# A change to a kernel

A Trainium2 kernel in raw Bass. Each change is traced through the code before it is run; then its result is given, and at the end why.

## The inputs

The reference program's inputs, by name, type and shape:

~~~text
x: float32 [4, 512, 128]
ctx_1024: float32 [4, 154, 128]
mask_BxSxS2_bk1: bool [4, 512, 154]
L0_ffn_w1: float32 [512, 128]
L0_ffn_conv_w: float32 [512, 1, 3]
L0_ffn_conv_b: float32 [512]
L0_ffn_w2: float32 [128, 512]
L1_xattn_Wq: float32 [128, 128]
L1_xattn_bq: float32 [128]
L1_xattn_Wk: float32 [128, 128]
L1_xattn_bk: float32 [128]
L1_xattn_Wv: float32 [128, 128]
L1_xattn_bv: float32 [128]
L1_xattn_Wo: float32 [128, 128]
L1_xattn_bo: float32 [128]
L1_ffn_centroids: float32 [8, 128]
L1_ffn_Wp: float32 [128, 128]
L1_ffn_bp: float32 [128]
L1_ffn_W1: float32 [8, 128, 512]
L1_ffn_b1: float32 [8, 512]
L1_ffn_W2: float32 [8, 512, 128]
L1_ffn_b2: float32 [8, 128]
~~~

## The kernel

This version passes the check below. Parts that the changes do not touch are left out, as marked.

~~~python
from contextlib import ExitStack
import numpy as np
import concourse.bass as bass
from concourse import mybir
F32 = mybir.dt.float32
F16 = mybir.dt.float16
U8 = mybir.dt.uint8
U32 = mybir.dt.uint32
ALU = mybir.AluOpType
ACT = mybir.ActivationFunctionType
AX_X = mybir.AxisListType.X
P = 128
BATCH, SEQ, D = 4, 512, 128
KEYS = 154
HEADS, HD = 16, 8
GROUPS, PER_GROUP = 4, 4
TILES = SEQ // P
REST = KEYS - P
QUAD = 32
HIDDEN = 512
CH = HIDDEN // P
EXPERTS = 8
ROUND = 12582912.0
W1_SCALE = 256.0
MASKED = -10000.0
LN_EPS = 1e-5
RING = 16
PAIRS = (CH + 1) * GROUPS // 2
I32 = mybir.dt.int32
RSQRT_GUESS = 1597463007
NEWTON = 3
LN_STEPS = 3 + 3 * NEWTON
CENTROID_STEPS = 7 + 3 * NEWTON
DISTANCE_STEPS = 18 + 2 + 3 * NEWTON
RANK_STEPS = DISTANCE_STEPS + 2 + 3 * NEWTON + 2 + 2 * TILES
ROUTE_STEPS = RANK_STEPS + 10
MAX_HEADS = ((0, 3), (3, 3), (6, 3), (9, 3), (12, 2), (14, 2))
EXPERT_STEPS = {"max0_0": (1, 0), "max0_1": (1, 0), "max0_3": (1, 0), "max0_4": (1, 0), "max0_6": (1, 0),
                "max0_7": (0, 1), "max0_9": (0, 1), "shift0": (0, 1), "bias": (0, 1), "quant": (5, 4), "conv": (7, 5),
                "hq": (3, 4), "norm2": (4, 3), "query1": (2, 2), "max1_0": (1, 0), "max1_1": (0, 1), "max1_3": (1, 0),
                "max1_4": (0, 1), "max1_6": (1, 0), "max1_7": (0, 1), "max1_9": (1, 0), "shift1": (0, 1),
                "exp1": (0, 2), "out1": (1, 0), "copied1": (1, 0), "norm3": (0, 4)}
HIDDEN_STEPS, OUTPUT_STEPS = {}, {}
for _kind, _steps in enumerate((HIDDEN_STEPS, OUTPUT_STEPS)):
    _at = 0
    for _name, _n in EXPERT_STEPS.items():
        _steps[_name] = range(_at, _at + _n[_kind])
        _at += _n[_kind]
    assert _at == EXPERTS * (CH, TILES)[_kind]
EXPERT_ADDS = {name: range(e, e + 1) for e, name in
               enumerate(("quant", "steps", "conv", "hq", "norm2", "shift1", "exp1", "norm3"))}
LATE = 3
class Signal:
    def __init__(self, sem, per, first=0):
        self.sem, self.per, self.first = sem, per, first
    def at(self, b, k):
        return b * self.per + (k + self.first)
def build(nc, x, ctxt, ctx_km, mask_tm, mask_t, w1t, conv_w, conv_b, w2t, wq_t, bq, wk_t, bk_col, wv_t, kv_bias_in,
          wo_t, bo, cent, wp, wpt, bp, bp_col, moe_w1, moe_b1, moe_w2, moe_b2, ident_in, blocks_in, iota_in, out):
    with ExitStack() as ctx:
        def sb(name, shape, dt=F32):
            return ctx.enter_context(nc.sbuf_tensor(name, shape, dt))
        def sem(name):
            return ctx.enter_context(nc.semaphore(name))
        def sig(name, per, first=0):
            return Signal(sem(name), per, first)
# ... lines 67 to 69 left out
        ones = sb("ones", [P, P])
        head_blocks = sb("head_blocks", [P, HEADS])
        iota8 = sb("iota8", [P, EXPERTS])
# ... lines 73 to 75 left out
        abs_sums = sb("abs_sums", [P, 2])
        w_mean = sb("w_mean", [P, 2])
# ... lines 78 to 88 left out
        kv_bias = sb("kv_bias", [P, 2, 2 * D])
# ... lines 90 to 113 left out
        v_main = [sb(f"v_main{l}", [P, HEADS, QUAD]) for l in range(2)]
        v_rest = [sb(f"v_rest{l}", [P, HEADS, QUAD]) for l in range(2)]
        kv1 = sb("kv1", [P, 2, 2 * D])
# ... lines 117 to 124 left out
        o_t = sb("o_t", [P, GROUPS, SEQ])
# ... lines 126 to 157 left out
        hq = sb("hq", [P, TILES, HIDDEN], F16)
# ... lines 159 to 175 left out
        ps = ctx.enter_context(nc.psum_tensor("ps", [P, 8 * 512], F32))
        def bank(i, n=1):
            return ps[:, 512 * i:512 * (i + n)]
        def bank16(i):
            return bank(i).bitcast(F16)
        s_const = sem("s_const_loaded")
        s_bit_w = sem("s_bitnet_weights_loaded")
        s_proj_w = sem("s_projection_weights_loaded")
# ... lines 184 to 190 left out
        s_wsum = sem("s_weight_sums")
        s_bit = sem("s_bitnet_weights")
# ... lines 193 to 208 left out
        kv_mm = sig("kv_projected", 1)
        kv_out = sig("kv_biased", 1)
# ... lines 211 to 227 left out
        o_out = [sig(f"weighted_values_copied{l}", GROUPS) for l in range(2)]
# ... lines 229 to 274 left out
        def wait(eng, signal, b, k):
            eng.wait_ge(signal.sem, signal.at(b, k))
        block = ctx.enter_context(nc.Block())
        @block.sync
        def _(sp):
            sp.sem_inc(stored.sem, 16)
            def load_batch(b):
                sp.dma_start(x_in[:], x[b].rearrange("(t p) d -> p t d", p=P)).then_inc(x_loaded.sem, 16)
                sp.dma_start(ctx_t[:], ctxt[b]).then_inc(ctx_loaded.sem, 16)
                sp.dma_start(ctx_k[:], ctx_km[b]).then_inc(ctx_loaded.sem, 16)
                sp.dma_start(m_tok8[:], mask_tm[b].rearrange("(t p) k -> p t k", p=P)).then_inc(mask_loaded.sem, 16)
                sp.dma_start(m_key8[:], mask_t[b]).then_inc(mask_loaded.sem, 16)
            load_batch(0)
            sp.dma_start(w1_raw, w1t).then_inc(s_bit_w, 16)
            sp.dma_start(w2_raw.rearrange("p (c d) -> p c d", c=CH), w2t.rearrange("(c p) d -> p c d", p=P)).then_inc(s_bit_w, 16)
            sp.dma_start(cw[:], conv_w.rearrange("(c p) k -> p c k", p=P)).then_inc(s_bit_w, 16)
            sp.dma_start(cb[:], conv_b).then_inc(s_bit_w, 16)
            sp.dma_start(ew1_raw.rearrange("p (e f) -> p e f", e=EXPERTS), moe_w1.rearrange("e d f -> d e f")).then_inc(s_exp_w1, 16)
            sp.dma_start(ew2[:], moe_w2.rearrange("e (c p) d -> p e c d", p=P)).then_inc(s_exp_rest, 16)
            sp.dma_start(eb1[:], moe_b1).then_inc(s_exp_rest, 16)
            sp.dma_start(eb2[:], moe_b2).then_inc(s_exp_rest, 16)
            def load_next(b):
                wait(sp, x1_out, b - 1, 1)
                load_batch(b)
            def store(m):
                wait(sp, y_used, m, 1 + TILES * EXPERTS)
                sp.dma_start(out[m].rearrange("(t p) d -> p t d", p=P), y_sum[:]).then_inc(stored.sem, 16)
            load_next(1)
            with sp.Fori(2, BATCH) as b:
                load_next(b)
                store(b - 2)
            store(BATCH - 2)
            store(BATCH - 1)
            sp.wait_ge(stored.sem, 16 * (BATCH + 1))
        @block.gpsimd
        def _(pool):
            for n, t in enumerate([*k_main, *k_rest]):
                nc.gpsimd.memset(t[:].rearrange("p a b -> p (a b)").bitcast(F32), 0.0).then_inc(s_pool_set, 1)
            pool.wait_ge(s_const, 48)
            pool.wait_ge(s_memset, 7)
            def square(m):
                wait(pool, z_out, m, 1)
                nc.gpsimd.tensor_tensor(z_sq[:], zc[:, :, 0:D], zc[:, :, 0:D], ALU.mult).then_inc(z_squared.sem, 1)
            def turn(b, experts):
                def blocks(l, k_t):
                    nc.gpsimd.tensor_tensor(k_blocks[l][:], k_t.unsqueeze(1).broadcast_to([P, HEADS, KEYS]),
                                            head_blocks[:].unsqueeze(2).broadcast_to([P, HEADS, KEYS]),
                                            ALU.mult).then_inc(kb_ready[l].sem, 1)
                def features(l, keys):
                    by_head = keys.rearrange("p c (h d) -> p c h d", d=HD)
                    nc.gpsimd.tensor_copy(k_feat[l][:, :, :, 0:HD], by_head).then_inc(kf_ready[l].sem, 1)
                    nc.gpsimd.tensor_copy(k_feat[l][:, :, :, HD:2 * HD], by_head).then_inc(kf_ready[l].sem, 1)
                    wait(pool, kf_ready[l], b, 1)
                    nc.gpsimd.tensor_tensor(k_feat[l][:, :, :, 2 * HD:3 * HD], by_head, k_feat[l][:, :, :, 0:HD],
                                            ALU.subtract).then_inc(kf_ready[l].sem, 1)
                wait(pool, ctx_loaded, b, 32)
                wait(pool, mask_loaded, b, 32)
                if not experts:
                    features(0, ctx_k[:])
                blocks(0, ctx_t[:, 0:KEYS])
                nc.gpsimd.tensor_copy(m_tok[:], m_tok8[:]).then_inc(masks.sem, 1)
                if experts:
                    features(0, ctx_k[:])
                nc.gpsimd.tensor_copy(m_key[:], m_key8[:]).then_inc(masks.sem, 1)
                wait(pool, k1t_out, b, 1)
                wait(pool, kv_out, b, 1)
                if experts:
                    square(b - 1)
                blocks(1, k1_t[:])
                features(1, kv1[:, :, 0:D])
                wait(pool, x2_out, b, TILES)
                nc.gpsimd.tensor_tensor(x2_bo[:], x2[:], bo_s[:].unsqueeze(1).broadcast_to([P, TILES, D]),
                                        ALU.add).then_inc(x2b_out.sem, 1)
            turn(0, False)
            with pool.Fori(1, BATCH) as b:
                turn(b, True)
            square(BATCH - 1)
        @block.scalar
        def _(act):
            act.dma_start(head_blocks[:], blocks_in).then_inc(s_const, 16)
            act.dma_start(ident[:], ident_in).then_inc(s_const, 16)
            act.dma_start(wkv_s[:, 0:D], wk_t).then_inc(s_kv_w, 16)
            act.dma_start(wkv_s[:, D:2 * D], wv_t).then_inc(s_kv_w, 16)
            act.dma_start(bk_s[:], bk_col).then_inc(s_kv_w, 16)
            act.dma_start(kv_bias[:], kv_bias_in).then_inc(s_kv_w, 16)
            act.dma_start(iota8[:], iota_in).then_inc(s_const, 16)
            act.dma_start(wq_s[:], wq_t).then_inc(s_proj_w, 16)
            act.dma_start(bq_s[:], bq.partition_broadcast(P)).then_inc(s_proj_w, 16)
            act.dma_start(wo_s[:], wo_t).then_inc(s_proj_w, 16)
            act.dma_start(bo_s[:], bo.partition_broadcast(P)).then_inc(s_proj_w, 16)
            act.dma_start(wp_c[:, 0:D], wp).then_inc(s_proj_w, 16)
            act.dma_start(wp_t, wpt).then_inc(s_proj_w, 16)
            act.dma_start(zc_bias[:, 0:D], bp.partition_broadcast(P)).then_inc(s_proj_w, 16)
            act.dma_start(bp_s[:], bp_col).then_inc(s_proj_w, 16)
            act.dma_start(cent_s[:], cent).then_inc(s_proj_w, 16)
            def normalised_transposed(m):
                wait(act, xn2_tr, m, 1)
                nc.scalar.activation(xn_t[:], bank(3), ACT.Copy).then_inc(xn2_out.sem, 1)
                nc.scalar.activation(x_hi[:], bank(3), ACT.Copy).then_inc(xn2_out.sem, 1)
            def weights_by_expert(m):
                wait(act, comb_tr, m, 1)
                nc.scalar.activation(comb_t[:], bank(4)[0:EXPERTS, :], ACT.Copy).then_inc(combt_out.sem, 1)
            def gelus(m, steps):
                for n in steps:
                    e, c = divmod(n, CH)
                    wait(act, h_mm, m, n + 1)
                    if e >= 2:
                        wait(act, y_mm, m, e - 1)
                    nc.scalar.activation(hidden[:, e % 2, c], bank(5), ACT.Gelu, bias=eb1[:, n:n + 1],
                                         scale=1.0 / W1_SCALE).then_inc(gelu.sem, 1)
            def bring_table(function):
                nc.scalar.activation(table[:], ones[:, 0:1], function)
            def k_operands(b, l):
                wait(act, kf_t[l], b, 1)
                src = bank16(4).rearrange("p (c g k) -> p c g k", c=2, g=GROUPS)
                if l == 0:
                    act.wait_ge(s_pool_set, 4)
                for j in range(PER_GROUP):
                    quad = slice(QUAD * j, QUAD * (j + 1))
                    nc.scalar.activation(k_main[l][quad, j::PER_GROUP, :], src[quad, 0],
                                         ACT.Copy).then_inc(k_ready[l].sem, 1)
                    nc.scalar.activation(k_rest[l][quad, :, quad], src[quad, 1, :, quad],
                                         ACT.Copy).then_inc(k_ready[l].sem, 1)
            def values(b, l, src):
                v_by_head = src.rearrange("p c (h d) -> p c h d", d=HD)
                nc.scalar.activation(v_main[l][:, :, 0:HD], v_by_head[:, 0], ACT.Copy).then_inc(v_ready[l].sem, 1)
                for j in range(PER_GROUP):
                    quad = slice(QUAD * j, QUAD * (j + 1))
                    nc.scalar.activation(v_rest[l][quad, j::PER_GROUP, 0:HD], v_by_head[quad, 1, j::PER_GROUP],
                                         ACT.Copy).then_inc(v_ready[l].sem, 1)
            def q_transposed(b, l):
                wait(act, qh_t[l], b, 1)
                nc.scalar.activation(q_hi_t[:], bank16(2 if l == 0 else 4)[:, 0:SEQ],
                                     ACT.Copy).then_inc(qh_out[l].sem, 1)
            def first_operands(b):
                wait(act, ctx_loaded, b, 32)
                k_operands(b, 0)
                q_transposed(b, 0)
                wait(act, kv_mm, b, 1)
                nc.scalar.activation(k1_t[:], bank(1)[:, 0:KEYS], ACT.Identity,
                                     bias=bk_s[:, 0:1]).then_inc(k1t_out.sem, 1)
                values(b, 0, ctx_k[:])
            def turn(b, experts, last=False):
                def experts_at(point, part=slice(None)):
                    if experts:
                        gelus(b - 1, HIDDEN_STEPS.get(point, range(0))[part])
                def attention(l):
                    wait(act, q_split[l], b, 1)
                    for part in (slice(0, HD), slice(2 * HD, 3 * HD)):
                        nc.scalar.activation(q_feat[:, :, :, part], q_hi[:].rearrange("p t (h d) -> p t h d", d=HD),
                                             ACT.Copy).then_inc(q_hi2[l].sem, 1)
                    def q_operand(t):
                        wait(act, qf_t[l], b, t + 1)
                        nc.scalar.activation(q_op[:, :, t * P:(t + 1) * P],
                                             bank16(4)[:, 0:SEQ].rearrange("p (g k) -> p g k", g=GROUPS),
                                             ACT.Copy).then_inc(q_out[l].sem, 1)
                    for t in range(TILES):
                        for p in range(3):
                            experts_at(f"max{l}_{3 * t + p}")
                            if p == 1 and t >= 1:
                                q_operand(t - 1)
                    bring_table(ACT.Exp)
                    q_operand(TILES - 1)
                    for k in range(PAIRS):
                        wait(act, s_key[l], b, k + 1)
                        if 2 * k + 1 >= RING:
                            wait(act, pv[l], b, (2 * k + 1 - RING) // 5 + 1)
                        slot = 2 * k % RING
                        nc.scalar.activation(probs[:, slot:slot + 2, :],
                                             bank(2 * (k % 2), 2).rearrange("p (c t) -> p c t", c=2),
                                             ACT.Exp).then_inc(exped[l].sem, 1)
                    if experts:
                        bring_table(ACT.Gelu)
# ... lines 448 to 475 left out
                for t in range(TILES):
                    wait(act, hq_whole, b, t + 1)
                    nc.scalar.activation(hq[:, t], h_whole[:, t], ACT.Identity,
                                         bias=minus_round[:, 0:1]).then_inc(hq_out.sem, 1)
                for t in range(TILES):
                    wait(act, hq_tr, b, t + 1)
                    nc.scalar.activation(hq_t[:, t].rearrange("p c k -> p (c k)"), bank16(4)[:, 0:HIDDEN],
                                         ACT.Copy).then_inc(hqt_out.sem, 1)
                experts_at("norm2")
                wait(act, kv_out, b, 1)
                values(b, 1, kv1[:, :, D:2 * D])
                wait(act, xn1_tr, b, 1)
# ... lines 488 to 508 left out
        def _(dve):
            def inverse_root(then, a, root, t):
                then(nc.vector.tensor_scalar(root.bitcast(I32), a.bitcast(I32), 1, None, ALU.logical_shift_right))
                then(nc.vector.tensor_scalar(root.bitcast(I32), root.bitcast(I32), -1, RSQRT_GUESS, ALU.mult, ALU.add))
                for _ in range(NEWTON):
                    then(nc.vector.tensor_tensor(t, root, root, ALU.mult))
                    then(nc.vector.scalar_tensor_tensor(out=t, in0=t, scalar=-0.5, in1=a, op0=ALU.mult, op1=ALU.mult))
                    then(nc.vector.scalar_tensor_tensor(out=root, in0=t, scalar=1.5, in1=root, op0=ALU.add,
                                                        op1=ALU.mult))
            for l in range(2):
                nc.vector.memset(k_feat[l][:].rearrange("p c h f -> p (c h f)").bitcast(F32), 0.0).then_inc(s_wabs, 1)
                nc.vector.memset(v_main[l][:], 0.0).then_inc(s_wabs, 1)
                nc.vector.memset(v_rest[l][:], 0.0).then_inc(s_wabs, 1)
            nc.vector.memset(q_feat[:].rearrange("p t h f -> p (t h f)").bitcast(F32), 0.0).then_inc(s_wabs, 1)
            nc.vector.memset(ones[:], 1.0).then_inc(s_wabs, 1)
            nc.vector.memset(h_pad[:, :, 0:SEQ + 2:SEQ + 1], 0.0).then_inc(s_wabs, 1)
            dve.wait_ge(s_wabs, 9)
            for l in range(2):
                shift_part = slice(3 * HD, 3 * HD + 2)
                nc.vector.memset(k_feat[l][:, 0, :, shift_part], 1.0).then_inc(s_wabs, 1)
                nc.vector.memset(v_main[l][:, :, HD:HD + 1], 1.0).then_inc(s_wabs, 1)
                for j in range(PER_GROUP):
                    rows = slice(QUAD * j, QUAD * j + REST)
                    nc.vector.memset(k_feat[l][rows, 1, :, shift_part], 1.0).then_inc(s_wabs, 1)
                    nc.vector.memset(v_rest[l][rows, j::PER_GROUP, HD:HD + 1], 1.0).then_inc(s_wabs, 1)
            dve.wait_ge(s_wabs, 29)
            for n in range(7):
                nc.vector.memset(top[:], 0.0).then_inc(s_memset, 1)
                dve.wait_ge(s_memset, n + 1)
            dve.wait_ge(s_const, 48)
            nc.vector.tensor_copy(ident16[:], ident[:]).then_inc(s_ident, 1)
            nc.vector.tensor_scalar(mask_diag[:], ident[:], MASKED, None, ALU.mult).then_inc(s_ident, 1)
            nc.vector.memset(minus_round[:], -ROUND).then_inc(s_ident, 1)
            def sum_bitnet_weights():
                dve.wait_ge(s_bit_w, 64)
                nc.vector.tensor_reduce(abs_sums[:, 0:1], w1_raw, AX_X, ALU.add,
                                        apply_absolute_value=True).then_inc(s_bit, 1)
                nc.vector.tensor_reduce(abs_sums[:, 1:2], w2_raw, AX_X, ALU.add,
                                        apply_absolute_value=True).then_inc(s_bit, 1)
            def make_bitnet_weights():
                dve.wait_ge(s_wsum, 1)
                nc.vector.tensor_scalar(w_mean[:], bank(5)[:, 0:2], 1.0 / (HIDDEN * D), 1e-5, ALU.mult,
                                        ALU.max).then_inc(s_bit, 1)
                dve.wait_ge(s_bit, 3)
                nc.vector.reciprocal(w_scale[:], w_mean[:]).then_inc(s_bit, 1)
                dve.wait_ge(s_bit, 4)
                nc.vector.reciprocal(w_step[:], w_scale[:]).then_inc(s_bit, 1)
                done = 5
                for n, (raw, bit) in enumerate(((w1_raw, bit_w1[:]), (w2_raw, bit_w2[:].rearrange("p c d -> p (c d)")))):
                    nc.vector.tensor_scalar(raw, raw, w_scale[:, n:n + 1], ROUND, ALU.mult, ALU.add).then_inc(s_bit, 1)
                    dve.wait_ge(s_bit, done + 1)
                    nc.vector.tensor_scalar(raw, raw, ROUND, 1.0, ALU.subtract, ALU.min).then_inc(s_bit, 1)
                    dve.wait_ge(s_bit, done + 2)
                    nc.vector.tensor_scalar(bit, raw, -1.0, None, ALU.max).then_inc(s_bit, 1)
                    done += 3
            done = [0]
            def next_centroid_step(instruction):
                done[0] += 1
                instruction.then_inc(s_cent, 1)
                dve.wait_ge(s_cent, done[0])
            def project_centroids():
                next_centroid_step(nc.vector.tensor_tensor(cent_sq, cent_s[:], cent_s[:], ALU.mult))
                next_centroid_step(nc.vector.tensor_reduce(cent_n[:, 0:1], cent_sq, AX_X, ALU.add))
                next_centroid_step(nc.vector.tensor_scalar(cent_n[:, 0:1], cent_n[:, 0:1], 1e-14, None, ALU.max))
                inverse_root(next_centroid_step, cent_n[:, 0:1], cent_n[:, 1:2], cent_n[:, 2:3])
                next_centroid_step(nc.vector.tensor_scalar(cent_n[:, 2:3], cent_n[:, 1:2], 0.95, 1.0, ALU.mult,
                                                           ALU.min))
                next_centroid_step(nc.vector.tensor_scalar(cent_s[:], cent_s[:], cent_n[:, 2:3], None, ALU.mult))
                nc.vector.tensor_scalar(bq_s[:], bq_s[:], HD ** -0.5, None, ALU.mult).then_inc(s_bq, 1)
                nc.vector.tensor_scalar(bp_mat, ones[:], bp_s[:, 0:1], None, ALU.mult).then_inc(s_bp, 1)
                assert done[0] == CENTROID_STEPS
            def transpose_centroids():
                dve.wait_ge(s_cent_pe, 1)
                next_centroid_step(nc.vector.tensor_copy(cent_t[:], bank(6)[:, 0:EXPERTS]))
                next_centroid_step(nc.vector.tensor_tensor(cent_t_sq[:], cent_t[:], cent_t[:], ALU.mult))
            def centroid_constants():
                dve.wait_ge(s_cent_pe, 2)
                next_centroid_step(nc.vector.tensor_scalar(c_norm[:], bank(7)[:, 0:EXPERTS], 0.99, None, ALU.min))
                next_centroid_step(nc.vector.tensor_scalar(c_rest[:], c_norm[:], -1.0, 1.0, ALU.mult, ALU.add))
                next_centroid_step(nc.vector.tensor_copy(zc_bias[:, D:], bank(7)[:, 16:16 + EXPERTS]))
                next_centroid_step(nc.vector.tensor_copy(wp_c[:, D:], bank(7)[:, 32:32 + EXPERTS]))
            def spread(a):
                return a.unsqueeze(2).broadcast_to([P, TILES, EXPERTS])
            def all_tokens(a):
                return a.unsqueeze(1).broadcast_to([P, TILES, EXPERTS])
            def low_half(m):
                wait(dve, xn2_out, m, 2)
                nc.vector.tensor_tensor(x_lo[:], xn_t[:], x_hi[:], ALU.subtract).then_inc(xlo_out.sem, 1)
            def projection(m):
                wait(dve, z_mm, m, 1)
                nc.vector.tensor_tensor(
                    zc[:].rearrange("p (c t) f -> p c t f", c=2),
                    bank(2, 2).rearrange("p (c x) -> p c x", c=2)[:, :, 0:2 * (D + EXPERTS)].rearrange(
                        "p c (t f) -> p c t f", t=2),
                    zc_bias[:].unsqueeze(1).unsqueeze(1).broadcast_to([P, 2, 2, D + EXPERTS]),
                    ALU.add).then_inc(z_out.sem, 1)
            def stepper(m, first):
                step = [first]
                def then(instruction):
                    step[0] += 1
                    instruction.then_inc(route.sem, 1)
                    wait(dve, route, m, step[0])
                return step, then
# ... lines 612 to 668 left out
            def start_sum(m):
                wait(dve, b2_mm, m, 1)
                wait(dve, stored, m, 0)
                nc.vector.tensor_tensor(y_sum[:], bank(4).rearrange("p (t d) -> p t d", t=TILES), x3[:],
                                        ALU.add).then_inc(y_used.sem, 1)
            def expert_adds(m, experts_range):
                for e in experts_range:
                    wait(dve, y_mm, m, e + 1)
                    for t in range(TILES):
                        wait(dve, y_used, m, 1 if e == 0 else 1 + TILES * (e - 1) + t + 1)
                        nc.vector.scalar_tensor_tensor(out=y_sum[:, t], in0=bank(6 + e % 2)[:, t * D:(t + 1) * D],
                                                       scalar=comb[:, t, e:e + 1], in1=y_sum[:, t], op0=ALU.mult,
                                                       op1=ALU.add).then_inc(y_used.sem, 1)
            def layernorm(b, n, src, dst, shrink=1.0, stats=True):
                if stats:
                    for t in range(TILES):
                        nc.vector.bn_stats(moments[:, t], src[:, t]).then_inc(ln_mom[n].sem, 1)
                wait(dve, ln_mom[n], b, TILES)
                nc.vector.memset(gate[:], 0.0)
                for t in range(TILES):
                    nc.vector.bn_aggr(mean_var[:, t], moments[:, t]).then_inc(ln_mom[n].sem, 1)
                wait(dve, ln_mom[n], b, 2 * TILES)
                count = [0]
                def then(instruction):
                    count[0] += 1
                    instruction.then_inc(ln_rstd[n].sem, 1)
                    wait(dve, ln_rstd[n], b, count[0])
                then(nc.vector.tensor_scalar(newton[:, 0], mean_var[:, :, 1], LN_EPS, shrink, ALU.add, ALU.mult))
                inverse_root(then, newton[:, 0], rstd[:], newton[:, 1])
                assert count[0] == LN_STEPS
                for t in range(TILES):
                    nc.vector.tensor_scalar(dst[:, t], src[:, t], mean_var[:, t, 0:1], rstd[:, t:t + 1],
                                            ALU.subtract, ALU.mult).then_inc(ln_out[n].sem, 1)
                wait(dve, ln_out[n], b, TILES)
            def split_q(b, l):
                nc.vector.tensor_copy(q_hi[:], q_f[:]).then_inc(q_split[l].sem, 1)
                wait(dve, q_split[l], b, 1)
                nc.vector.tensor_tensor(q_feat[:, :, :, HD:2 * HD], q_f[:].rearrange("p t (h d) -> p t h d", d=HD),
                                        q_hi[:].rearrange("p t (h d) -> p t h d", d=HD),
                                        ALU.subtract).then_inc(q_split[l].sem, 1)
            def first_norm(b):
                wait(dve, x_loaded, b, 16)
                layernorm(b, 0, x_in, q_f, shrink=float(HD))
                split_q(b, 0)
            def low_expert_weights():
                dve.wait_ge(s_ew1, 1)
                nc.vector.scalar_tensor_tensor(out=ew1_lo[:].rearrange("p e f -> p (e f)"), in0=ew1_raw,
                                               scalar=W1_SCALE, in1=ew1_hi[:].rearrange("p e f -> p (e f)"),
                                               op0=ALU.mult, op1=ALU.subtract).then_inc(s_ew1_lo, 1)
            def turn(b, experts, last=False):
                def experts_at(point):
                    if experts:
                        expert_adds(b - 1, EXPERT_ADDS[point])
                def attention(l, meanwhile):
                    for t in range(TILES):
                        for p in range(3):
                            m = 3 * t + p
                            (h0, n), _ = MAX_HEADS[2 * p], MAX_HEADS[2 * p + 1]
                            wait(dve, s_tok[l], b, m + 1)
                            scores = bank(2 * (m % 2), 2).rearrange("p (c x) -> p c x", c=2)[:, :, 0:n * KEYS]
                            nc.vector.tensor_reduce(neg_max[:, t, h0:h0 + 2 * n].rearrange("p (c h) -> p c h", c=2),
                                                    scores.rearrange("p c (h k) -> p c h k", k=KEYS), AX_X, ALU.max,
                                                    negate=True).then_inc(maxed[l].sem, 1)
                        wait(dve, maxed[l], b, 3 * t + 3)
                        nc.vector.tensor_copy(q_feat[:, t, :, 3 * HD], neg_max[:, t]).then_inc(shift[l].sem, 1)
                        wait(dve, shift[l], b, 2 * t + 1)
                        nc.vector.tensor_tensor(q_feat[:, t, :, 3 * HD + 1], neg_max[:, t], q_feat[:, t, :, 3 * HD],
                                                ALU.subtract).then_inc(shift[l].sem, 1)
                    for g in range(GROUPS):
                        for work in meanwhile[g]:
                            work()
                        wait(dve, pv[l], b, g + 1)
                        nc.vector.tensor_copy(o_t[:, g], bank(4)).then_inc(o_out[l].sem, 1)
                    wait(dve, o_tok[l], b, 1)
                    o = bank(0, 4).rearrange("p (s f) -> p s f", f=QUAD)
                    nc.vector.reciprocal(denom[:], o[:, :, HD]).then_inc(attn_out[l].sem, 1)
                    wait(dve, attn_out[l], b, 1)
                    nc.vector.tensor_tensor(attn[:].rearrange("p t (h d) -> p (t h) d", d=HD), o[:, :, 0:HD],
                                            denom[:].unsqueeze(2).broadcast_to([P, TILES * HEADS, HD]),
                                            ALU.mult).then_inc(attn_out[l].sem, 1)
                    wait(dve, attn_out[l], b, 2)
                wait(dve, kv_mm, b, 1)
                nc.vector.tensor_tensor(kv1[:].rearrange("p c n -> p (c n)"), bank(0), kv_bias[:].rearrange(
                    "p c n -> p (c n)"), ALU.add).then_inc(kv_out.sem, 1)
                if experts:
                    low_half(b - 1)
                    projection(b - 1)
                    attention(0, [[lambda: route_distances(b - 1)], [lambda: route_ranks(b - 1)],
                                  [lambda: route_weights(b - 1)], []])
                else:
                    attention(0, [[make_bitnet_weights], [project_centroids], [], []])
                nc.vector.tensor_tensor(x1[:], x_in[:], attn[:], ALU.add).then_inc(x1_out.sem, 1)
# ... lines 761 to 826 left out
                    nc.vector.scalar_tensor_tensor(out=x2[:, t], in0=bank(t)[:, 0:D], scalar=a_step[:, t:t + 1],
                                                   in1=x1[:, t], op0=ALU.mult, op1=ALU.add).then_inc(x2_out.sem, 1)
                    wait(dve, x2_out, b, t + 1)
                    nc.vector.memset(gate[:], 0.0)
                    nc.vector.bn_stats(moments[:, t], x2[:, t]).then_inc(ln_mom[2].sem, 1)
                layernorm(b, 2, x2, xn, stats=False)
                experts_at("norm2")
                if not experts:
                    dve.wait_ge(s_bq, 1)
                wait(dve, q_mm, b, 1)
                nc.vector.scalar_tensor_tensor(out=q_f[:], in0=bank(0).rearrange("p (t d) -> p t d", t=TILES),
                                               scalar=HD ** -0.5, in1=bq_s[:].unsqueeze(1).broadcast_to([P, TILES, D]),
                                               op0=ALU.mult, op1=ALU.add).then_inc(q_ready.sem, 1)
                wait(dve, q_ready, b, 1)
                split_q(b, 1)
                next_norm = [] if last else [lambda: first_norm(b + 1)]
                if experts:
                    attention(1, [[lambda: experts_at("shift1")], next_norm, [lambda: experts_at("exp1")], []])
                else:
                    attention(1, [[transpose_centroids, low_expert_weights], next_norm, [], []])
                wait(dve, o_mm, b, 1)
                wait(dve, x2b_out, b, 1)
                nc.vector.tensor_tensor(x3[:], bank(0).rearrange("p (t d) -> p t d", t=TILES), x2_bo[:],
                                        ALU.add).then_inc(x3_out.sem, 1)
                wait(dve, x3_out, b, 1)
                layernorm(b, 3, x3, xn)
                if not experts:
                    centroid_constants()
                experts_at("norm3")
            first_norm(0)
            sum_bitnet_weights()
            turn(0, False)
            with dve.Fori(1, BATCH - 1) as b:
                turn(b, True)
            turn(BATCH - 1, True, last=True)
            low_half(BATCH - 1)
            projection(BATCH - 1)
            route_distances(BATCH - 1)
# ... lines 865 to 869 left out
        def _(pe):
            pe.wait_ge(s_memset, 7)
            pe.wait_ge(s_ident, 3)
            def transposed(dst, src):
                for t in range(TILES):
                    mm = nc.tensor.transpose(dst[:, t * P:(t + 1) * P], src[:, t],
                                             ident[:] if dst.dtype == F32 else ident16[:])
                return mm
            def norm_transposes(m):
                wait(pe, ln_out[3], m, TILES)
                transposed(bank(3), xn).then_inc(xn2_tr.sem, 1)
            def projection(m, b):
                wait(pe, xn2_out, m, 2)
                wait(pe, qh_out[0], b, 1)
                pe.wait_ge(s_cent, CENTROID_STEPS + 6)
                n = D + EXPERTS
                for t in range(TILES):
                    mm = nc.tensor.matmul(bank(2 + t // 2)[:, t % 2 * n:(t % 2 + 1) * n], xn_t[:, t * P:(t + 1) * P],
                                          wp_c[:], start=True, stop=True)
                mm.then_inc(z_mm.sem, 1)
            def bias_products(m, meanwhile):
                wait(pe, route, m, ROUTE_STEPS)
                pe.wait_ge(s_exp_rest, 48)
                for t in range(TILES):
                    mm = nc.tensor.transpose(bank(4)[0:EXPERTS, t * P:(t + 1) * P], comb[:, t], ident[:])
                mm.then_inc(comb_tr.sem, 1)
                meanwhile()
                wait(pe, combt_out, m, 1)
                for t in range(TILES):
                    mm = nc.tensor.matmul(bank(4)[:, t * D:(t + 1) * D], comb_t[:, t * P:(t + 1) * P], eb2[:],
                                          start=True, stop=True)
                mm.then_inc(b2_mm.sem, 1)
            def hidden_step(m, n):
                if n == 0:
                    wait(pe, xlo_out, m, 1)
                    pe.wait_ge(s_ew1_lo, 1)
                    pe.wait_ge(s_exp_rest, 48)
                else:
                    wait(pe, gelu, m, n)
                e, c = divmod(n, CH)
                w = slice(c * P, (c + 1) * P)
                nc.tensor.matmul(bank(5), ew1_hi[:, e, w], x_hi[:], start=True, stop=False)
                nc.tensor.matmul(bank(5), ew1_hi[:, e, w], x_lo[:], start=False, stop=False)
                nc.tensor.matmul(bank(5), ew1_lo[:, e, w], x_hi[:], start=False, stop=True).then_inc(h_mm.sem, 1)
            def output_step(m, n):
                e, t = divmod(n, TILES)
                if t == 0:
                    wait(pe, gelu, m, CH * (e + 1))
                    if e >= 2:
                        wait(pe, y_used, m, 1 + TILES * (e - 1))
                for c in range(CH):
                    mm = nc.tensor.matmul(bank(6 + e % 2)[:, t * D:(t + 1) * D],
                                          hidden[:, e % 2, c, t * P:(t + 1) * P], ew2[:, e, c],
                                          start=(c == 0), stop=(c == CH - 1))
                if t == TILES - 1:
                    mm.then_inc(y_mm.sem, 1)
            def expert_steps(m, hidden_steps, output_steps):
                hidden_steps, output_steps = list(hidden_steps), list(output_steps)
                while hidden_steps or output_steps:
                    if hidden_steps:
                        hidden_step(m, hidden_steps.pop(0))
                    if output_steps and (not hidden_steps or
                                         hidden_steps[0] >= CH * (output_steps[0] // TILES + 1)):
                        output_step(m, output_steps.pop(0))
            def key_features(b, l):
                wait(pe, kf_ready[l], b, 3)
                for c in range(2):
                    for g in range(GROUPS):
                        mm = nc.tensor.transpose(bank16(4)[:, (4 * c + g) * P:(4 * c + g + 1) * P],
                                                 k_feat[l][:, c, 4 * g:4 * g + 4, :].rearrange("p h f -> p (h f)"),
                                                 ident16[:])
                mm.then_inc(kf_t[l].sem, 1)
            def q_transposes(b, l):
                wait(pe, q_split[l], b, 1)
                for t in range(TILES):
                    mm = nc.tensor.transpose(bank16(2 if l == 0 else 4)[:, t * P:(t + 1) * P], q_hi[:, t], ident16[:])
                mm.then_inc(qh_t[l].sem, 1)
            def first_products(b, x3_waited):
                key_features(b, 0)
                q_transposes(b, 0)
                wait(pe, ctx_loaded, b, 32)
                nc.tensor.matmul(bank(1)[:, 0:KEYS], wkv_s[:, 0:D], ctx_t[:, 0:KEYS], start=True, stop=True)
                if x3_waited:
                    wait(pe, x3_out, b - 1, 1)
                for c in range(2):
                    mm = nc.tensor.matmul(bank(0)[:, c * 2 * D:(c + 1) * 2 * D], ctx_t[:, c * KEYS:c * KEYS + P],
                                          wkv_s[:], start=True, stop=True)
                mm.then_inc(kv_mm.sem, 1)
            def turn(b, experts, last=False):
                def experts_at(point):
                    if experts:
                        expert_steps(b - 1, HIDDEN_STEPS.get(point, ()), OUTPUT_STEPS.get(point, ()))
                def score_pair(l, k):
                    if k >= 2:
                        wait(pe, exped[l], b, k - 1)
                    for slot in range(2):
                        n = 2 * k + slot
                        g, j = divmod(n, 5)
                        keys, c = (k_main[l][:, 4 * g + j], 0) if j < 4 else (k_rest[l][:, g], 1)
                        dst = bank(2 * (k % 2) + slot)
                        mm = nc.tensor.matmul(dst, keys, q_op[:, g], start=True, stop=(l == 1))
                        if l == 0:
                            mm = nc.tensor.matmul(dst, mask_diag[:], m_key[:, c], start=False, stop=True)
                    mm.then_inc(s_key[l].sem, 1)
                def weighted_values(l, g):
                    wait(pe, exped[l], b, (5 * g + 4) // 2 + 1)
                    if g >= 1:
                        wait(pe, o_out[l], b, g)
                    if g == 0:
                        wait(pe, v_ready[l], b, 5)
                    for c in range(2):
                        for j in range(PER_GROUP):
                            quad = slice(QUAD * j, QUAD * (j + 1))
                            n = 5 * g + (j if c == 0 else 4)
                            mm = nc.tensor.matmul(bank(4)[quad, :], (v_rest if c else v_main)[l][:, 4 * g + j, :],
                                                  probs[:, n % RING, :], start=(c == 0), stop=(c == 1),
                                                  tile_position=(0, QUAD * j))
                    mm.then_inc(pv[l].sem, 1)
                def attention(l):
                    wait(pe, kb_ready[l], b, 1)
                    wait(pe, qh_out[l], b, 1)
# ... lines 991 to 1042 left out
                    for g in range(GROUPS):
                        wait(pe, o_out[l], b, g + 1)
                        for t in range(TILES):
                            mm = nc.tensor.transpose(bank(t)[:, g * P:(g + 1) * P], o_t[:, g, t * P:(t + 1) * P],
                                                     ident[:])
                    mm.then_inc(o_tok[l].sem, 1)
                if experts:
                    norm_transposes(b - 1)
                else:
                    pe.wait_ge(s_bit, 2)
                    nc.tensor.matmul(bank(5)[:, 0:2], ones[:], abs_sums[:], start=True,
                                     stop=True).then_inc(s_wsum, 1)
                wait(pe, kv_out, b, 1)
                wait(pe, k1t_out, b, 1)
                attention(0)
                if experts:
                    bias_products(b - 1, lambda: experts_at("bias"))
                else:
                    pe.wait_ge(s_cent, CENTROID_STEPS)
                    nc.tensor.transpose(bank(6)[:, 0:EXPERTS], cent_s[:],
# ... lines 1063 to 1087 left out
                def down_product(t):
                    for c in range(CH):
                        mm = nc.tensor.matmul(bank(t)[:, 0:D], hq_t[:, t, c], bit_w2[:, c], start=(c == 0),
                                              stop=(c == CH - 1))
                    mm.then_inc(down.sem, 1)
# ... lines 1093 to 1102 left out
                wait(pe, hqt_out, b, TILES)
                down_product(TILES - 1)
                experts_at("norm2")
                wait(pe, ln_out[2], b, TILES)
                transposed(bank(4), xn).then_inc(xn1_tr.sem, 1)
                wait(pe, xn1_out, b, 1)
                for t in range(TILES):
                    mm = nc.tensor.matmul(bank(0)[:, t * D:(t + 1) * D], xn_t[:, t * P:(t + 1) * P], wq_s[:],
                                          start=True, stop=True)
                mm.then_inc(q_mm.sem, 1)
                experts_at("query1")
                q_transposes(b, 1)
                attention(1)
                experts_at("out1")
                wait(pe, attn_out[1], b, 2)
                transposed(bank(4), attn).then_inc(a_tr.sem, 1)
# ... lines 1119 to 1124 left out
                if not experts:
                    pe.wait_ge(s_cent, CENTROID_STEPS + 2)
                    pe.wait_ge(s_bp, 1)
                    nc.tensor.matmul(bank(7)[:, 0:EXPERTS], ones[:], cent_t_sq[:], start=True, stop=True)
                    nc.tensor.matmul(bank(7)[:, 16:16 + EXPERTS], bp_mat, cent_t[:], start=True, stop=True)
                    nc.tensor.matmul(bank(7)[:, 32:32 + EXPERTS], wp_t, cent_t[:], start=True,
                                     stop=True).then_inc(s_cent_pe, 1)
                if not last:
                    first_products(b + 1, True)
                experts_at("norm3")
            pe.wait_ge(s_proj_w, 16 * 9)
            pe.wait_ge(s_kv_w, 16 * 4)
            first_products(0, False)
            turn(0, False)
            with pe.Fori(1, BATCH - 1) as b:
                turn(b, True)
            turn(BATCH - 1, True, last=True)
            norm_transposes(BATCH - 1)
            projection(BATCH - 1, BATCH - 1)
# ... lines 1144 to 1149 left out
def kernel(x, ctx_1024, mask_BxSxS2_bk1, L0_ffn_w1, L0_ffn_conv_w, L0_ffn_conv_b, L0_ffn_w2, L1_xattn_Wq, L1_xattn_bq,
# ... lines 1151 to 1163 left out
    kv_bias = np.zeros((PER_GROUP, QUAD, 2, 2 * D), bkv.dtype)
    kv_bias[:, :, 0] = bkv
    kv_bias[:, :REST, 1] = bkv
    arrays = {
# ... lines 1168 to 1187 left out
        "iota_in": np.tile(np.arange(EXPERTS, dtype=np.float32), (P, 1)),
# ... lines 1189 to 1191 left out
    args = [nc.dram_tensor(n, a.shape, mybir.dt.from_np(a.dtype), kind="ExternalInput").ap()
            for n, a in arrays.items()]
    out = nc.dram_tensor("out_dram", (BATCH, SEQ, D), F32, kind="ExternalOutput").ap()
# ... lines 1195 to 1198 left out
~~~

## The check

Each version is built for the chip and then run in the instruction-level simulator with its race detector on. The run must end, and the outputs must be finite and agree with the reference within bounds. A version can fail by a data race, a semaphore race, a deadlock, NaN or inf, wrong values, a read of memory that it has not written, or a refusal by the build. The simulator fills memory that was never written with NaN and refuses most reads of bytes that still belong to an earlier tile.

## Change 1, to the kernel above

~~~diff
--- before.py
+++ after.py
@@ -36,10 +36,10 @@
 ROUTE_STEPS = RANK_STEPS + 10
 MAX_HEADS = ((0, 3), (3, 3), (6, 3), (9, 3), (12, 2), (14, 2))
 EXPERT_STEPS = {"max0_0": (1, 0), "max0_1": (1, 0), "max0_3": (1, 0), "max0_4": (1, 0), "max0_6": (1, 0),
-                "max0_7": (0, 1), "max0_9": (0, 1), "shift0": (0, 1), "bias": (0, 1), "quant": (5, 4), "conv": (7, 5),
-                "hq": (3, 4), "norm2": (4, 3), "query1": (2, 2), "max1_0": (1, 0), "max1_1": (0, 1), "max1_3": (1, 0),
-                "max1_4": (0, 1), "max1_6": (1, 0), "max1_7": (0, 1), "max1_9": (1, 0), "shift1": (0, 1),
-                "exp1": (0, 2), "out1": (1, 0), "copied1": (1, 0), "norm3": (0, 4)}
+                "max0_7": (0, 1), "max0_9": (0, 1), "shift0": (0, 1), "bias": (0, 1), "quant": (5, 3), "conv": (6, 5),
+                "hq": (3, 3), "norm2": (4, 3), "query1": (2, 2), "max1_0": (1, 0), "max1_1": (1, 1), "max1_3": (1, 0),
+                "max1_4": (0, 1), "max1_5": (0, 1), "max1_6": (1, 0), "max1_7": (0, 1), "max1_9": (1, 0),
+                "exp1": (0, 3), "out1": (1, 1), "copied1": (1, 0), "norm3": (0, 4)}
 HIDDEN_STEPS, OUTPUT_STEPS = {}, {}
 for _kind, _steps in enumerate((HIDDEN_STEPS, OUTPUT_STEPS)):
     _at = 0
@@ -289,6 +289,7 @@
             sp.dma_start(w2_raw.rearrange("p (c d) -> p c d", c=CH), w2t.rearrange("(c p) d -> p c d", p=P)).then_inc(s_bit_w, 16)
             sp.dma_start(cw[:], conv_w.rearrange("(c p) k -> p c k", p=P)).then_inc(s_bit_w, 16)
             sp.dma_start(cb[:], conv_b).then_inc(s_bit_w, 16)
+            sp.wait_ge(s_proj_w, 16 * 10)
             sp.dma_start(ew1_raw.rearrange("p (e f) -> p e f", e=EXPERTS), moe_w1.rearrange("e d f -> d e f")).then_inc(s_exp_w1, 16)
             sp.dma_start(ew2[:], moe_w2.rearrange("e (c p) d -> p e c d", p=P)).then_inc(s_exp_rest, 16)
             sp.dma_start(eb1[:], moe_b1).then_inc(s_exp_rest, 16)
@@ -310,7 +311,7 @@
         def _(pool):
             for n, t in enumerate([*k_main, *k_rest]):
                 nc.gpsimd.memset(t[:].rearrange("p a b -> p (a b)").bitcast(F32), 0.0).then_inc(s_pool_set, 1)
-            pool.wait_ge(s_const, 48)
+            pool.wait_ge(s_const, 32)
             pool.wait_ge(s_memset, 7)
             def square(m):
                 wait(pool, z_out, m, 1)
@@ -357,7 +358,7 @@
             act.dma_start(wkv_s[:, D:2 * D], wv_t).then_inc(s_kv_w, 16)
             act.dma_start(bk_s[:], bk_col).then_inc(s_kv_w, 16)
             act.dma_start(kv_bias[:], kv_bias_in).then_inc(s_kv_w, 16)
-            act.dma_start(iota8[:], iota_in).then_inc(s_const, 16)
+            act.dma_start(iota8[:], iota_in).then_inc(s_proj_w, 16)
             act.dma_start(wq_s[:], wq_t).then_inc(s_proj_w, 16)
             act.dma_start(bq_s[:], bq.partition_broadcast(P)).then_inc(s_proj_w, 16)
             act.dma_start(wo_s[:], wo_t).then_inc(s_proj_w, 16)
@@ -535,7 +536,7 @@
             for n in range(7):
                 nc.vector.memset(top[:], 0.0).then_inc(s_memset, 1)
                 dve.wait_ge(s_memset, n + 1)
-            dve.wait_ge(s_const, 48)
+            dve.wait_ge(s_const, 32)
             nc.vector.tensor_copy(ident16[:], ident[:]).then_inc(s_ident, 1)
             nc.vector.tensor_scalar(mask_diag[:], ident[:], MASKED, None, ALU.mult).then_inc(s_ident, 1)
             nc.vector.memset(minus_round[:], -ROUND).then_inc(s_ident, 1)
@@ -567,6 +568,7 @@
                 instruction.then_inc(s_cent, 1)
                 dve.wait_ge(s_cent, done[0])
             def project_centroids():
+                dve.wait_ge(s_proj_w, 16 * 10)
                 next_centroid_step(nc.vector.tensor_tensor(cent_sq, cent_s[:], cent_s[:], ALU.mult))
                 next_centroid_step(nc.vector.tensor_reduce(cent_n[:, 0:1], cent_sq, AX_X, ALU.add))
                 next_centroid_step(nc.vector.tensor_scalar(cent_n[:, 0:1], cent_n[:, 0:1], 1e-14, None, ALU.max))
@@ -715,6 +717,10 @@
                 nc.vector.scalar_tensor_tensor(out=ew1_lo[:].rearrange("p e f -> p (e f)"), in0=ew1_raw,
                                                scalar=W1_SCALE, in1=ew1_hi[:].rearrange("p e f -> p (e f)"),
                                                op0=ALU.mult, op1=ALU.subtract).then_inc(s_ew1_lo, 1)
+            def bias_keys_values(b):
+                wait(dve, kv_mm, b, 1)
+                nc.vector.tensor_tensor(kv1[:].rearrange("p c n -> p (c n)"), bank(0), kv_bias[:].rearrange(
+                    "p c n -> p (c n)"), ALU.add).then_inc(kv_out.sem, 1)
             def turn(b, experts, last=False):
                 def experts_at(point):
                     if experts:
@@ -738,7 +744,7 @@
                         for work in meanwhile[g]:
                             work()
                         wait(dve, pv[l], b, g + 1)
-                        nc.vector.tensor_copy(o_t[:, g], bank(4)).then_inc(o_out[l].sem, 1)
+                        nc.vector.tensor_copy(o_t[:, g], bank(4 + g % 2)).then_inc(o_out[l].sem, 1)
                     wait(dve, o_tok[l], b, 1)
                     o = bank(0, 4).rearrange("p (s f) -> p s f", f=QUAD)
                     nc.vector.reciprocal(denom[:], o[:, :, HD]).then_inc(attn_out[l].sem, 1)
@@ -747,9 +753,6 @@
                                             denom[:].unsqueeze(2).broadcast_to([P, TILES * HEADS, HD]),
                                             ALU.mult).then_inc(attn_out[l].sem, 1)
                     wait(dve, attn_out[l], b, 2)
-                wait(dve, kv_mm, b, 1)
-                nc.vector.tensor_tensor(kv1[:].rearrange("p c n -> p (c n)"), bank(0), kv_bias[:].rearrange(
-                    "p c n -> p (c n)"), ALU.add).then_inc(kv_out.sem, 1)
                 if experts:
                     low_half(b - 1)
                     projection(b - 1)
@@ -852,9 +855,12 @@
                 layernorm(b, 3, x3, xn)
                 if not experts:
                     centroid_constants()
+                if not last:
+                    bias_keys_values(b + 1)
                 experts_at("norm3")
             first_norm(0)
             sum_bitnet_weights()
+            bias_keys_values(0)
             turn(0, False)
             with dve.Fori(1, BATCH - 1) as b:
                 turn(b, True)
@@ -973,15 +979,15 @@
                     mm.then_inc(s_key[l].sem, 1)
                 def weighted_values(l, g):
                     wait(pe, exped[l], b, (5 * g + 4) // 2 + 1)
-                    if g >= 1:
-                        wait(pe, o_out[l], b, g)
+                    if g >= 2:
+                        wait(pe, o_out[l], b, g - 1)
                     if g == 0:
                         wait(pe, v_ready[l], b, 5)
                     for c in range(2):
                         for j in range(PER_GROUP):
                             quad = slice(QUAD * j, QUAD * (j + 1))
                             n = 5 * g + (j if c == 0 else 4)
-                            mm = nc.tensor.matmul(bank(4)[quad, :], (v_rest if c else v_main)[l][:, 4 * g + j, :],
+                            mm = nc.tensor.matmul(bank(4 + g % 2)[quad, :], (v_rest if c else v_main)[l][:, 4 * g + j, :],
                                                   probs[:, n % RING, :], start=(c == 0), stop=(c == 1),
                                                   tile_position=(0, QUAD * j))
                     mm.then_inc(pv[l].sem, 1)
@@ -1106,6 +1112,8 @@
                 wait(pe, ln_out[2], b, TILES)
                 transposed(bank(4), xn).then_inc(xn1_tr.sem, 1)
                 wait(pe, xn1_out, b, 1)
+                if not experts:
+                    pe.wait_ge(s_proj_w, 16 * 10)
                 for t in range(TILES):
                     mm = nc.tensor.matmul(bank(0)[:, t * D:(t + 1) * D], xn_t[:, t * P:(t + 1) * P], wq_s[:],
                                           start=True, stop=True)
@@ -1132,7 +1140,6 @@
                 if not last:
                     first_products(b + 1, True)
                 experts_at("norm3")
-            pe.wait_ge(s_proj_w, 16 * 9)
             pe.wait_ge(s_kv_w, 16 * 4)
             first_products(0, False)
             turn(0, False)
~~~

### Trace

1. The diff, hunk by hunk.
- EXPERT_STEPS: counts move among points; "max1_5" is new, "shift1" goes, "exp1" is (0, 3), "out1" is (1, 1).
- SP: a wait for `s_proj_w` 160 before the expert weight loads.
- Pool and DVE: `s_const` wait 48 becomes 32. ACT: `iota8` now increments `s_proj_w`.
- DVE `project_centroids`: new wait for `s_proj_w` 160.
- DVE: new `bias_keys_values`, taken from the head of `turn` and called before turn 0 and near the end of each turn but the last (bank 0, `kv1`, `kv_out`).
- DVE attention: `o_t` is copied from `bank(4 + g % 2)`.
- PE `weighted_values`: writes `bank(4 + g % 2)`, with `o_out` waited only for g >= 2, at g - 1.
- PE: the early `s_proj_w` wait for 144 goes; one for 160 stands before the first `wq_s` product.

2. Constants. `s_const` now gets `head_blocks` and `ident`, 2 × 16 = 32, so a wait for 32 means both landed. `s_proj_w` gets `iota8` plus nine others, 160. The Trainium skill's DMA page says only the full count means the data has landed; every new wait uses the full total, so no partial count is relied on.

3. Do the readers of the moved weights still follow a wait? `project_centroids` waits for 160 before `cent_s`, `bq_s` and `bp_s`. The printed `iota_in` load belongs to the same count, and the route functions run later on DVE. Pool's `bo_s` read waits on `x2_out`, issued by DVE after that wait. PE reads `wq_s` after its own wait. `wp_c` follows `s_cent`. PE still waits for `s_kv_w` 64 before `first_products`. These close.

4. `bias_keys_values`: it waits `kv_mm` at (b, 1) before reading bank 0. PE's `kv_mm` follows `s_kv_w` 64, which covers `kv_bias`. For b + 1, DVE rewrites `kv1` after `x3_out`; the old readers, ACT `values` and Pool `features(1)`, precede `v_ready[1]` and `kf_ready[1]`, on which PE's attention(1) operands depend, and `o_mm` follows attention(1). PE waits `kv_out` before attention(0) of the next turn. Could it block? PE issues the bank 0 products of `first_products(b + 1, True)` after `x3_out`, before "norm3", while DVE calls `bias_keys_values` before its own "norm3". No cycle there.

5. Step totals. Hidden: 5 from max0, then 10, 16, 19, 23, 25 after query1; max1_0, _1, _3, _6, _9 give 30; out1 31; copied1 32. Outputs: max0_7 1, max0_9 2, shift0 3, bias 4, quant 7, conv 12, hq 15, norm2 18, query1 20, max1_1 21, max1_4 22, max1_5 23, max1_7 24, exp1 27, out1 28, norm3 32. Both satisfy the assertion, 8 × 4 = 32. ACT's loop offers max1_5, but that step has no hidden work. Whether PE's attention has that point is in left-out lines.

6. Are the banks of the odd groups free in the expert turns? Bank 5 also holds `h_mm`. In attention(0), hidden step 4 at max0_6 is the last before the products; ACT runs its Gelu before the Exp instructions on its strict FIFO, and group 1 waits `exped` at (5 + 4) // 2 + 1 = 5. That closes the Gelu read. After attention, the loop `wait(pe, o_out[l], b, g + 1)` reaches 4 before PE goes on, which protects the last copy from bank 5. Reuse within the alternation: group 2 waits `o_out` 1, group 3 waits `o_out` 2, matching banks 4 and 5.

7. Bank 5 in turn 0. PE writes it with `nc.tensor.matmul(bank(5)[:, 0:2], ones[:], abs_sums[:]...)` and increments `s_wsum`. DVE reads it in `make_bitnet_weights` with `nc.vector.tensor_scalar(w_mean[:], bank(5)[:, 0:2], ...)`, which is `meanwhile[0]` of attention(0), run after the last `shift` and before `wait(dve, pv[l], b, 1)`. What holds PE's group 1 write to bank 5 until that read is done?
- Formerly group 1 waited `o_out` 1, incremented by DVE's group 0 copy after `make_bitnet_weights`. That wait is gone for g = 1, and the bank was 4 then.
- Now group 1 waits only `exped` 5. The exponentials hang on `s_key`, and those on `q_op`, which needs DVE's `shift` values. The `shift` increments come before the bank 5 read, so they do not cover it.
- `v_ready` 5 comes from ACT; ring slot waits use PE's `pv`. PE's printed `s_bit` wait is for 2, the two absolute sums, whereas the read increments it to 3.
So the group 1 matmuls, with `start=True` over every quadrant of bank 5, are unordered against the DVE read. The Trainium skill's PSUM page says that a TensorE write and a VectorE read in one bank and quadrant need a semaphore between them. Being probably earlier in time is not an order. The middle of PE's attention is left out; the printed lines give none.

8. Remaining: the expert order in turn 1. DVE `attention(1, ...)` runs `experts_at("exp1")` in `meanwhile[2]`, which is expert 6, and waits `y_mm` at 7. That increment is on output step 27 (e = 6, t = 3). "exp1" now covers outputs 24, 25 and 26; step 27 is in "out1", which PE issues only after `attention(1)` returns. `attention(1)` ends by waiting `o_out` up to 4, and DVE's third copy stands behind the `y_mm` wait. PE waits for `o_out` 3, DVE for `y_mm` 7: a cycle. Formerly exp1 ended at output 28, so step 27 was inside it. This hang is certain, but only when turn 1 is reached.

9. Weighing. Two faults stand. The unordered pair on bank 5 lies in turn 0, at group 1 of the first attention; the cycle over `y_mm` and `o_out` lies in the second attention of turn 1. A detector that follows semaphore order meets the bank 5 pair first, whatever the timing; one that needed the accesses to overlap could let it by, and the run would then hang. The forecast is a data race on PSUM bank 5, with the hang as the alternative.

Verdict before the run: it fails with a data race (chance of passing: 3 in 100).

### Result

The version failed with a data race.

~~~text
PsumBankConflict: PSUM bank conflict (core 0): PE WRITE(ps) and the earlier DVE READ(ps) both use PSUM bank 5, partitions 0-31, and nothing orders them: the earlier instruction is DVE instruction #90 and engine PE is only synchronized with DVE instructions through #89.
Prior Instruction I-1213 : DVE TensorScalarPtr wait:S[s_weight_sums]>=1 out=[dt.float32@w_mean_set:[[2, 128], [1, 2]]] in=[dt.float32@ps_set+2560:[[4096, 128], [1, 2]], 0.0000152587890625, 0.00001] op0=AluOpType.mult reverse0=False op1=AluOpType.max reverse1=False apply_transpose=False is_tensor_scalar_addr=False is_scalar_tensor_tensor=False is_tensor_tensor_scan=False negate_second_output=False  update:S[s_bitnet_weights]++1
Current Instruction I-3408 :  PE Matmult wait:S[exponentials0]>=5 out=[dt.float32@ps_set+2560:[[4096, 32], [1, 512]]] in=[dt.float32@probs_set+2560:[[8192, 128], [1, 512]], dt.float32@v_main0_set+128:[[512, 128], [1, 32]]] start_tensor_calc=True stop_tensor_calc=False tile_size=(128, 32) tile_position=(0, 0) 
~~~

## Trying a fix

Step 7 found it: PE's `v_main0` product, behind `exponentials0` 5, overwrites bank 5, unordered with DVE #90 reading `w_mean`'s input. In turn 0, group 1 needs `s_bit` 3. Step 8's cycle is mended too: `quant` at 4 outputs, `out1` at none, put step 27 inside `exp1`.

~~~diff
--- before.py
+++ after.py
@@ -37,8 +37,8 @@
 MAX_HEADS = ((0, 3), (3, 3), (6, 3), (9, 3), (12, 2), (14, 2))
 EXPERT_STEPS = {"max0_0": (1, 0), "max0_1": (1, 0), "max0_3": (1, 0), "max0_4": (1, 0), "max0_6": (1, 0),
-                "max0_7": (0, 1), "max0_9": (0, 1), "shift0": (0, 1), "bias": (0, 1), "quant": (5, 3), "conv": (6, 5),
+                "max0_7": (0, 1), "max0_9": (0, 1), "shift0": (0, 1), "bias": (0, 1), "quant": (5, 4), "conv": (6, 5),
                 "hq": (3, 3), "norm2": (4, 3), "query1": (2, 2), "max1_0": (1, 0), "max1_1": (1, 1), "max1_3": (1, 0),
                 "max1_4": (0, 1), "max1_5": (0, 1), "max1_6": (1, 0), "max1_7": (0, 1), "max1_9": (1, 0),
-                "exp1": (0, 3), "out1": (1, 1), "copied1": (1, 0), "norm3": (0, 4)}
+                "exp1": (0, 3), "out1": (1, 0), "copied1": (1, 0), "norm3": (0, 4)}
 HIDDEN_STEPS, OUTPUT_STEPS = {}, {}
 for _kind, _steps in enumerate((HIDDEN_STEPS, OUTPUT_STEPS)):
@@ -980,4 +980,6 @@
                 def weighted_values(l, g):
                     wait(pe, exped[l], b, (5 * g + 4) // 2 + 1)
+                    if l == 0 and g == 1 and not experts:
+                        pe.wait_ge(s_bit, 3)
                     if g >= 2:
                         wait(pe, o_out[l], b, g - 1)
~~~

DVE raises `s_bit` to 3 on the bank 5 read and needs no later PE product for it, so the wait closes the race without a cycle. Outputs still total 32; steps 24 to 27 are issued by the end of `exp1`, and step 23 falls in `max1_5`, before Gelu 28 needs it. The main risk is whether PE's left-out loop offers `max1_5`, or another bank 5 user there. A pass is likely. Chance of passing: 84 in 100.

The patched version passed the check.

The run confirms that the patched version passes; it was not run on a chip. The `s_bit` 3 wait cures the race and gives up only the freedom of group 1 in turn 0 to start before DVE's read. The redistribution removes step 8's cycle on the printed lines, but no run tested either hunk alone. The forecast named PE's left-out `max1_5` point as a risk; the pass shows no fault there.

## Why change 1 failed

The deciding rule is that two engines using one PSUM bank and quadrant need an order between them; it stands in the message and on the Trainium skill's PSUM page. Before the change all groups used bank 4, and group 1 waited for the copy that follows the read. A chip errs only if the accesses overlap or invert; the long softmax chain makes that unlikely but nothing forbids it (not run).

The trace in hindsight. The forecast of the trace was right, and step 7 decided it. Step 7 rested partly on the left-out middle of PE's attention; the message settles that no order stands there. Step 5 left open whether PE offers `max1_5`. The patched version's totals count on that point for step 23, and it passed.

Step 8's cycle holds on the printed lines. The run stopped earlier, so that hang was never seen. The patched version lacks it: with `"quant": (5, 4)` and `"out1": (1, 0)`, the three outputs of `exp1` are steps 25 to 27.

To carry over. When an accumulator starts alternating between two PSUM banks and a wait is relaxed to match, list every access to the new bank by another engine in the same quadrants, one-time setup reads included, and check that the remaining semaphore waits, direct or through other engines, still order each against the accumulator's accesses.
